# A change to a kernel

A Trainium2 kernel in raw Bass. Each change is traced through the code before it is run; then its result is given, and at the end why.

## The kernel

This version passes the check below.

~~~python
from contextlib import ExitStack
import numpy as np
import concourse.bass as bass
from concourse import mybir
F32 = mybir.dt.float32
I32 = mybir.dt.int32
ALU = mybir.AluOpType
ACT = mybir.ActivationFunctionType
P = 128
Q = 32
N_FIELDS = 32
GROUP = P // N_FIELDS
BLOCK = 128
GROUPS = BLOCK // GROUP
PAIRS = GROUPS // 2
SLOTS = 16
BATCH = 8
BATCHES = GROUPS // BATCH
PER_BATCH = BATCH // 2
XT_SLOTS = 8
QUADS = P // Q
JJ = N_FIELDS // QUADS
def build_tower(nc, table, ids, base, dense, w1, b1, w2, b2, w3, out):
    D = table.shape[1]
    DC = D // P
    B = out.shape[1]
    NB = B // BLOCK
    H1 = w1.shape[2]
    H2 = w2.shape[2]
    N1, N2 = H1 // P, H2 // P
    assert N_FIELDS == Q and GROUP == QUADS and NB * BLOCK == B
    with ExitStack() as ctx:
        def sb(name, shape, dt=F32):
            return ctx.enter_context(nc.sbuf_tensor(name, shape, dt))
        def bank(name):
            return ctx.enter_context(nc.psum_tensor(name, [P, 512], F32))
        def sem(name):
            return ctx.enter_context(nc.semaphore(name))
        ids_sb = sb("ids_sb", [P, ids.shape[1]], I32)
        base_sb = sb("base_sb", [P, 1], I32)
        row_ids = sb("row_ids", [P, ids.shape[1]], I32)
        zeros = sb("zeros", [P, P])
        ident = sb("ident", [P, P])
        rows = sb("rows", [P, SLOTS, D])
        xt = sb("xt", [P, XT_SLOTS, 2, DC, P])
        pairs = sb("pairs", [P, JJ, BLOCK])
        w1_sb = sb("w1_sb", [P, JJ, H1])
        w2_sb = sb("w2_sb", [P, N1, H2])
        w3_sb = sb("w3_sb", [P, N2])
        b1_sb = sb("b1_sb", [P, N1])
        b2_sb = sb("b2_sb", [P, N2])
        h1 = sb("h1", [P, N1, BLOCK])
        h2 = sb("h2", [P, N2, BLOCK])
        y = sb("y", [1, B])
        xt_ps = [bank(f"xt_ps{n}") for n in range(2)]
        dots_ps = [ctx.enter_context(nc.psum_tensor(f"dots_ps{n}", [P, BATCH, P], F32)) for n in range(2)]
        mlp_ps = [bank(f"mlp_ps{n}") for n in range(2)]
        ids_in = sem("ids_in")
        weights_in = sem("weights_in")
        small_in = sem("small_in")
        dense_in = sem("dense_in")
        zeros_set = sem("zeros_set")
        ident_set = sem("ident_set")
        pairs_zeroed = sem("pairs_zeroed")
        ids_ready = sem("ids_ready")
        gathered = [sem(f"gathered{n}") for n in range(SLOTS)]
        transposed = sem("transposed")
        xt_moved = sem("xt_moved")
        dots_done = sem("dots_done")
        dots_moved_dve = sem("dots_moved_dve")
        dots_moved_act = sem("dots_moved_act")
        l1_done = sem("l1_done")
        h1_ready = sem("h1_ready")
        l2_done = sem("l2_done")
        h2_ready = sem("h2_ready")
        l3_done = sem("l3_done")
        y_ready = sem("y_ready")
        stored = sem("stored")
        dense_rows = [pairs[Q * q + Q - 1:Q * q + Q, :, :] for q in range(dense.shape[1])]
        def dot_squares(n, samples):
            for s in samples:
                for q in range(QUADS):
                    col = s * Q + n * BATCH
                    yield (pairs[Q * q:Q * q + Q - 1, :, col:col + BATCH],
                           dots_ps[n % 2][Q * s:Q * s + Q - 1, :, Q * s + JJ * q:Q * s + JJ * (q + 1)]
                           .rearrange("i g j -> i j g"))
        block = ctx.enter_context(nc.Block())
        @block.sync
        def _(sp):
            sp.dma_start(ids_sb[:], ids).then_inc(ids_in, 16)
            sp.wait_ge(pairs_zeroed, 1)
            for q in range(len(dense_rows)):
                sp.dma_start(dense_rows[q], dense[0, q]).then_inc(dense_in, 16)
            for j in range(JJ):
                sp.wait_ge(gathered[2 * j], 16)
                sp.dma_start(w1_sb[:, j, :], w1[:, j, :]).then_inc(weights_in, 16)
            sp.dma_start(w2_sb[:], w2).then_inc(weights_in, 16)
            with sp.Fori(1, NB) as b:
                sp.wait_ge(l1_done, N1 * b)
                for q in range(len(dense_rows)):
                    sp.dma_start(dense_rows[q], dense[bass.ds(b, 1), q]).then_inc(dense_in, 16)
            sp.wait_ge(y_ready, NB)
            sp.dma_start(out, y[:]).then_inc(stored, 16)
            sp.wait_ge(stored, 16)
        @block.gpsimd
        def _(pool):
            nc.gpsimd.memset(zeros[:], 0.0).then_inc(zeros_set, 1)
            pool.wait_ge(zeros_set, 1)
            nc.gpsimd.affine_select(out=ident[:], in_=zeros[:], compare_op=ALU.not_equal, fill=1.0, base=0,
                                    pattern=[[-1, P]], channel_multiplier=1).then_inc(ident_set, 1)
            def gather(g, source):
                nc.gpsimd.indirect_dma_start(
                    rows[:, g % SLOTS, :], None, table,
                    bass.IndirectOffsetOnAxis(ap=source[:, g:g + 1], axis=0)).then_inc(gathered[g % SLOTS], 16)
            pool.wait_ge(ids_ready, 1)
            for g in range(NB * GROUPS):
                if g >= SLOTS and g % 2 == 0:
                    pool.wait_ge(transposed, (g - SLOTS) // 2 + 1)
                nc.gpsimd.indirect_dma_start(
                    rows[:, g % SLOTS, :], None, table,
                    bass.IndirectOffsetOnAxis(ap=row_ids[:, g:g + 1], axis=0)).then_inc(gathered[g % SLOTS], 16)
        @block.vector
        def _(dve):
            dve.wait_ge(ids_in, 32)
            nc.vector.tensor_tensor(row_ids[:], ids_sb[:], base_sb[:, 0:1].to_broadcast([P, ids.shape[1]]),
                                    ALU.add).then_inc(ids_ready, 1)
            nc.vector.memset(pairs[:], 0.0).then_inc(pairs_zeroed, 1)
            def move_batch(n):
                for to, source in dot_squares(n, range(GROUP // 2, GROUP)):
                    last = nc.vector.tensor_copy(to, source)
                last.then_inc(dots_moved_dve, 1)
            dve.wait_ge(pairs_zeroed, 1)
            for n in range(BATCHES):
                dve.wait_ge(dots_done, n + 1)
                move_batch(n)
            with dve.Fori(1, NB) as b:
                for n in range(BATCHES):
                    if n == 0:
                        dve.wait_ge(l1_done, N1 * b)
                    dve.wait_ge(dots_done, b * BATCHES + (n + 1))
                    move_batch(n)
        @block.scalar
        def _(act):
            act.dma_start(base_sb[:], base).then_inc(ids_in, 16)
            act.dma_start(b1_sb[:], b1).then_inc(small_in, 16)
            act.dma_start(b2_sb[:], b2).then_inc(small_in, 16)
            act.dma_start(w3_sb[:], w3).then_inc(small_in, 16)
            def move_xt(b, p):
                act.wait_ge(transposed, b * PAIRS + (p + 1))
                nc.scalar.copy(xt[:, p % XT_SLOTS, :, :, :].rearrange("d g c n -> d (g c n)"),
                               xt_ps[p % 2][:]).then_inc(xt_moved, 1)
            def move_batch(n):
                for to, source in dot_squares(n, range(GROUP // 2)):
                    last = nc.scalar.copy(to, source)
                last.then_inc(dots_moved_act, 1)
            def relu1(b):
                for n in range(N1):
                    act.wait_ge(l1_done, b * N1 + (n + 1))
                    nc.scalar.activation(h1[:, n, :], mlp_ps[n % 2][:, 0:BLOCK], ACT.Relu,
                                         bias=b1_sb[:, n:n + 1]).then_inc(h1_ready, 1)
            def relu2(b):
                for n in range(N2):
                    act.wait_ge(l2_done, b * N2 + (n + 1))
                    nc.scalar.activation(h2[:, n, :], mlp_ps[n % 2][:, 0:BLOCK], ACT.Relu,
                                         bias=b2_sb[:, n:n + 1]).then_inc(h2_ready, 1)
            def keep_y(b):
                act.wait_ge(l3_done, b + 1)
                nc.scalar.copy(y[:, bass.ds(b * BLOCK, BLOCK)], mlp_ps[0][0:1, 0:BLOCK]).then_inc(y_ready, 1)
            for p in range(PAIRS):
                if p >= XT_SLOTS and p % PER_BATCH == 0:
                    act.wait_ge(dots_done, (p - XT_SLOTS) // PER_BATCH + 1)
                move_xt(0, p)
                if p == PER_BATCH:
                    act.wait_ge(pairs_zeroed, 1)
                if p and p % PER_BATCH == 0:
                    act.wait_ge(dots_done, p // PER_BATCH)
                    move_batch(p // PER_BATCH - 1)
            act.wait_ge(small_in, 48)
            with act.Fori(1, NB) as b:
                for p in range(PAIRS):
                    if p % PER_BATCH == 0:
                        act.wait_ge(dots_done, b * BATCHES + ((p - XT_SLOTS) // PER_BATCH + 1))
                    move_xt(b, p)
                    if p == PER_BATCH:
                        relu1(b - 1)
                    if p % PER_BATCH == 0:
                        act.wait_ge(dots_done, b * BATCHES + p // PER_BATCH)
                        move_batch((p // PER_BATCH - 1) % BATCHES)
                    if p == PER_BATCH + 1:
                        relu2(b - 1)
                    if p == PER_BATCH + 2:
                        keep_y(b - 1)
            act.wait_ge(dots_done, NB * BATCHES)
            move_batch(BATCHES - 1)
            relu1(NB - 1)
            relu2(NB - 1)
            act.wait_ge(l3_done, NB)
            nc.scalar.copy(y[:, (NB - 1) * BLOCK:], mlp_ps[0][0:1, 0:BLOCK]).then_inc(y_ready, 1)
        @block.tensor
        def _(pe):
            def transpose_two(b, p, first):
                if not (first and p < 2):
                    pe.wait_ge(xt_moved, b * PAIRS + (p - 1))
                for g in range(2):
                    slot = (2 * p + g) % SLOTS
                    turn = (2 * p + g) // SLOTS
                    pe.wait_ge(gathered[slot], b * (16 * GROUPS // SLOTS) + 16 * (turn + 1))
                    for c in range(DC):
                        last = nc.tensor.transpose(xt_ps[p % 2][:, (g * DC + c) * P:(g * DC + c + 1) * P],
                                                   rows[:, slot, c * P:(c + 1) * P], ident[:])
                last.then_inc(transposed, 1)
            def dot_two(b, p, first):
                n = p // PER_BATCH
                pe.wait_ge(xt_moved, b * PAIRS + (p + 1))
                if p % PER_BATCH == 0 and not (first and n < 2):
                    pe.wait_ge(dots_moved_dve, b * BATCHES + (n - 1))
                    pe.wait_ge(dots_moved_act, b * BATCHES + (n - 1))
                for g in range(2):
                    at = (2 * p + g) % BATCH
                    for c in range(DC):
                        x = xt[:, p % XT_SLOTS, g, c, :]
                        last = nc.tensor.matmul(dots_ps[n % 2][:, at, :], x, x, start=(c == 0), stop=(c == DC - 1))
                if p % PER_BATCH == PER_BATCH - 1:
                    last.then_inc(dots_done, 1)
            def layer1(b):
                pe.wait_ge(dots_moved_dve, BATCHES * (b + 1))
                pe.wait_ge(dots_moved_act, BATCHES * (b + 1))
                pe.wait_ge(dense_in, 16 * len(dense_rows) * (b + 1))
                for n in range(N1):
                    if n >= 2:
                        pe.wait_ge(h1_ready, b * N1 + (n - 1))
                    for j in range(JJ):
                        last = nc.tensor.matmul(mlp_ps[n % 2][:, 0:BLOCK], w1_sb[:, j, n * P:(n + 1) * P],
                                                pairs[:, j, :], start=(j == 0), stop=(j == JJ - 1))
                    last.then_inc(l1_done, 1)
            def layer2(b):
                pe.wait_ge(h1_ready, N1 * (b + 1))
                for n in range(N2):
                    for k in range(N1):
                        last = nc.tensor.matmul(mlp_ps[n % 2][:, 0:BLOCK], w2_sb[:, k, n * P:(n + 1) * P],
                                                h1[:, k, :], start=(k == 0), stop=(k == N1 - 1))
                    last.then_inc(l2_done, 1)
            def layer3(b):
                pe.wait_ge(h2_ready, N2 * (b + 1))
                for k in range(N2):
                    last = nc.tensor.matmul(mlp_ps[0][0:1, 0:BLOCK], w3_sb[:, k:k + 1], h2[:, k, :],
                                            start=(k == 0), stop=(k == N2 - 1))
                last.then_inc(l3_done, 1)
            pe.wait_ge(ident_set, 1)
            transpose_two(0, 0, True)
            for p in range(PAIRS):
                if p + 1 < PAIRS:
                    transpose_two(0, p + 1, True)
                dot_two(0, p, True)
            pe.wait_ge(weights_in, 16 * (JJ + 1))
            pe.wait_ge(small_in, 48)
            with pe.Fori(1, NB) as b:
                transpose_two(b, 0, False)
                for p in range(PAIRS):
                    if p + 1 < PAIRS:
                        transpose_two(b, p + 1, False)
                    dot_two(b, p, False)
                    if p == PER_BATCH - 1:
                        layer1(b - 1)
                    if p == PER_BATCH:
                        layer2(b - 1)
                    if p == PER_BATCH + 1:
                        layer3(b - 1)
            pe.wait_ge(y_ready, NB - 1)
            layer1(NB - 1)
            layer2(NB - 1)
            layer3(NB - 1)
def kernel(**inputs):
    import concourse.bacc as bacc
    from concourse.bass_utils import run_bass_kernel_spmd
    a = {k: np.asarray(v) for k, v in inputs.items()}
    ids, dense = a["ids"], a["dense_ctx"]
    B, F = ids.shape
    tables = [a[f"tbl_{f}"] for f in range(F)]
    nb = B // BLOCK
    by_group = ids.reshape(nb, GROUP, GROUPS, F).transpose(1, 3, 0, 2).reshape(P, nb * GROUPS)
    base = np.cumsum([0] + [t.shape[0] for t in tables[:-1]]).astype(np.int32)
    W1 = a["W_top1"]
    H1 = W1.shape[1]
    w1 = np.zeros((QUADS, Q, JJ, H1), W1.dtype)
    iu, ju = np.triu_indices(F, k=1)
    w1[ju // JJ, iu, ju % JJ] = W1[:len(iu)]
    nd = dense.shape[1]
    w1[np.arange(nd) // JJ, Q - 1, np.arange(nd) % JJ] = W1[len(iu):]
    arrays = {
        "table": np.concatenate(tables, axis=0),
        "ids": by_group,
        "base": np.tile(base, GROUP)[:, None],
        "dense": dense.reshape(nb, BLOCK, nd // JJ, JJ).transpose(0, 2, 3, 1),
        "w1": w1.reshape(P, JJ, H1),
        "b1": a["b_top1"].reshape(-1, P).T,
        "w2": a["W_top2"].reshape(H1 // P, P, -1).transpose(1, 0, 2),
        "b2": a["b_top2"].reshape(-1, P).T,
        "w3": a["W_top3"].reshape(-1, P).T,
    }
    arrays = {k: np.ascontiguousarray(v) for k, v in arrays.items()}
    nc = bacc.Bacc("TRN2", target_bir_lowering=False, num_devices=1)
    args = [nc.dram_tensor(k, v.shape, mybir.dt.from_np(v.dtype), kind="ExternalInput").ap() for k, v in arrays.items()]
    args.append(nc.dram_tensor("out", (1, B), F32, kind="ExternalOutput").ap())
    build_tower(nc, *args)
    got = run_bass_kernel_spmd(nc, [arrays], core_ids=[0]).results[0]["out"]
    return got.reshape(B, 1)
~~~

## The check

Each version is built for the chip and then run in the instruction-level simulator with its race detector on. The run must end, and the outputs must be finite and agree with the reference within bounds. A version can fail by a data race, a semaphore race, a deadlock, NaN or inf, wrong values, a read of memory that it has not written, or a refusal by the build. The simulator fills memory that was never written with NaN and refuses most reads of bytes that still belong to an earlier tile. The race detector takes semaphore waits and drains, with what follows from them, as order. Queue order serves between TensorE's matmuls and transposes, except in the row-tile case below; on another engine it does not order a compute instruction's write after an earlier compute instruction's read, whatever the distance. It also counts as data races, when nothing orders them, two engines on one PSUM bank and 32-partition quadrant, reads included; two matmuls from different row tiles of one tiling mode into one bank and quadrant; and two Pool instructions in which different Q7 cores both read or both write the same 16 partitions, the cores being counted from each operand's start partition. A wait on an engine's compute instruction covers its earlier compute instructions. Most reads of SBUF or PSUM bytes last written under another tensor's name are refused, padding included.

## Change 1, to the kernel above

~~~diff
--- before.py
+++ after.py
@@ -3,32 +3,36 @@
 import concourse.bass as bass
 from concourse import mybir
 F32 = mybir.dt.float32
+F32R = mybir.dt.float32r
 I32 = mybir.dt.int32
 ALU = mybir.AluOpType
 ACT = mybir.ActivationFunctionType
 P = 128
 Q = 32
+QUADS = P // Q
 N_FIELDS = 32
+LOOKED_UP = 4
 GROUP = P // N_FIELDS
+BATCH = 8
+SAMPLES = BATCH * GROUP
 BLOCK = 128
-GROUPS = BLOCK // GROUP
-PAIRS = GROUPS // 2
-SLOTS = 16
-BATCH = 8
-BATCHES = GROUPS // BATCH
-PER_BATCH = BATCH // 2
-XT_SLOTS = 8
-QUADS = P // Q
+BATCHES = BLOCK // SAMPLES
+PER_GATHER = P // SAMPLES
+GATHERS = (N_FIELDS - LOOKED_UP) // PER_GATHER
+FILLS = (GATHERS + 1) // 2
+SLOTS = BATCHES * GATHERS
 JJ = N_FIELDS // QUADS
-def build_tower(nc, table, ids, base, dense, w1, b1, w2, b2, w3, out):
+RING = 8
+def build_tower(nc, table, ids, base, small_tables, small_ids, chunk_rows, dense, w1, b1, w2, b2, w3, out):
     D = table.shape[1]
     DC = D // P
     B = out.shape[1]
     NB = B // BLOCK
-    H1 = w1.shape[2]
-    H2 = w2.shape[2]
+    NM = NB * BATCHES
+    H1, H2 = w1.shape[2], w2.shape[2]
     N1, N2 = H1 // P, H2 // P
-    assert N_FIELDS == Q and GROUP == QUADS and NB * BLOCK == B
+    KR, CHUNKS = chunk_rows.shape
+    assert N_FIELDS == Q and GROUP == QUADS and DC == 2 and FILLS == BATCH // 2 and CHUNKS % 2 == 0
     with ExitStack() as ctx:
         def sb(name, shape, dt=F32):
             return ctx.enter_context(nc.sbuf_tensor(name, shape, dt))
@@ -36,13 +40,19 @@
             return ctx.enter_context(nc.psum_tensor(name, [P, 512], F32))
         def sem(name):
             return ctx.enter_context(nc.semaphore(name))
-        ids_sb = sb("ids_sb", [P, ids.shape[1]], I32)
-        base_sb = sb("base_sb", [P, 1], I32)
-        row_ids = sb("row_ids", [P, ids.shape[1]], I32)
-        zeros = sb("zeros", [P, P])
+        ids_sb = sb("ids_sb", [P, NM, GATHERS], I32)
+        base_sb = sb("base_sb", [P, GATHERS], I32)
+        row_ids = sb("row_ids", [P, NM, GATHERS], I32)
         ident = sb("ident", [P, P])
+        small_ids_sb = sb("small_ids_sb", [KR, LOOKED_UP, B], I32)
+        chunk_rows_sb = sb("chunk_rows_sb", [KR, CHUNKS])
+        small_sb = sb("small_sb", [KR, 2, CHUNKS, D])
+        high = sb("high", [KR, RING, D], F32R)
+        low = sb("low", [KR, RING, D], F32R)
+        one_hot = sb("one_hot", [KR, RING, B], F32R)
+        found = sb("found", [P, DC, B, LOOKED_UP])
         rows = sb("rows", [P, SLOTS, D])
-        xt = sb("xt", [P, XT_SLOTS, 2, DC, P])
+        xt = sb("xt", [P, 2, DC, SAMPLES, N_FIELDS])
         pairs = sb("pairs", [P, JJ, BLOCK])
         w1_sb = sb("w1_sb", [P, JJ, H1])
         w2_sb = sb("w2_sb", [P, N1, H2])
@@ -54,18 +64,29 @@
         y = sb("y", [1, B])
         xt_ps = [bank(f"xt_ps{n}") for n in range(2)]
         dots_ps = [ctx.enter_context(nc.psum_tensor(f"dots_ps{n}", [P, BATCH, P], F32)) for n in range(2)]
+        found_ps = [[dots_ps[n][:, c * 4:(c + 1) * 4, :].rearrange("p g s -> p (g s)") for c in range(DC)]
+                    for n in range(2)]
         mlp_ps = [bank(f"mlp_ps{n}") for n in range(2)]
         ids_in = sem("ids_in")
+        small_in = [sem(f"small_in{k}") for k in range(LOOKED_UP)]
+        small_ids_in = sem("small_ids_in")
         weights_in = sem("weights_in")
-        small_in = sem("small_in")
+        biases_in = sem("biases_in")
         dense_in = sem("dense_in")
-        zeros_set = sem("zeros_set")
+        ident_zeroed = sem("ident_zeroed")
         ident_set = sem("ident_set")
         pairs_zeroed = sem("pairs_zeroed")
         ids_ready = sem("ids_ready")
+        high_ready = sem("high_ready")
+        low_ready = sem("low_ready")
+        one_hot_ready = sem("one_hot_ready")
+        chunk_used = sem("chunk_used")
+        found_done = sem("found_done")
+        found_kept = sem("found_kept")
         gathered = [sem(f"gathered{n}") for n in range(SLOTS)]
         transposed = sem("transposed")
         xt_moved = sem("xt_moved")
+        found_placed = sem("found_placed")
         dots_done = sem("dots_done")
         dots_moved_dve = sem("dots_moved_dve")
         dots_moved_act = sem("dots_moved_act")
@@ -88,11 +109,16 @@
         @block.sync
         def _(sp):
             sp.dma_start(ids_sb[:], ids).then_inc(ids_in, 16)
+            sp.dma_start(chunk_rows_sb[:], chunk_rows).then_inc(small_ids_in, 16)
+            for k in range(LOOKED_UP):
+                if k >= 2:
+                    sp.wait_ge(high_ready, (k - 1) * CHUNKS // 2)
+                    sp.wait_ge(low_ready, (k - 1) * CHUNKS // 2)
+                sp.dma_start(small_sb[:, k % 2, :, :], small_tables[k]).then_inc(small_in[k], 16)
             sp.wait_ge(pairs_zeroed, 1)
             for q in range(len(dense_rows)):
                 sp.dma_start(dense_rows[q], dense[0, q]).then_inc(dense_in, 16)
             for j in range(JJ):
-                sp.wait_ge(gathered[2 * j], 16)
                 sp.dma_start(w1_sb[:, j, :], w1[:, j, :]).then_inc(weights_in, 16)
             sp.dma_start(w2_sb[:], w2).then_inc(weights_in, 16)
             with sp.Fori(1, NB) as b:
@@ -104,51 +130,99 @@
             sp.wait_ge(stored, 16)
         @block.gpsimd
         def _(pool):
-            nc.gpsimd.memset(zeros[:], 0.0).then_inc(zeros_set, 1)
-            pool.wait_ge(zeros_set, 1)
-            nc.gpsimd.affine_select(out=ident[:], in_=zeros[:], compare_op=ALU.not_equal, fill=1.0, base=0,
+            nc.gpsimd.memset(ident[:], 0.0).then_inc(ident_zeroed, 1)
+            pool.wait_ge(ident_zeroed, 1)
+            nc.gpsimd.affine_select(out=ident[:], in_=ident[:], compare_op=ALU.not_equal, fill=1.0, base=0,
                                     pattern=[[-1, P]], channel_multiplier=1).then_inc(ident_set, 1)
-            def gather(g, source):
-                nc.gpsimd.indirect_dma_start(
-                    rows[:, g % SLOTS, :], None, table,
-                    bass.IndirectOffsetOnAxis(ap=source[:, g:g + 1], axis=0)).then_inc(gathered[g % SLOTS], 16)
             pool.wait_ge(ids_ready, 1)
-            for g in range(NB * GROUPS):
-                if g >= SLOTS and g % 2 == 0:
-                    pool.wait_ge(transposed, (g - SLOTS) // 2 + 1)
-                nc.gpsimd.indirect_dma_start(
-                    rows[:, g % SLOTS, :], None, table,
-                    bass.IndirectOffsetOnAxis(ap=row_ids[:, g:g + 1], axis=0)).then_inc(gathered[g % SLOTS], 16)
+            for m in range(NM):
+                for t in range(GATHERS):
+                    slot = m % BATCHES * GATHERS + t
+                    if m >= BATCHES and t % 2 == 0:
+                        pool.wait_ge(transposed, (m - BATCHES) * FILLS + t // 2 + 1)
+                    nc.gpsimd.indirect_dma_start(
+                        rows[:, slot, :], None, table,
+                        bass.IndirectOffsetOnAxis(ap=row_ids[:, m, t:t + 1], axis=0)).then_inc(gathered[slot], 16)
         @block.vector
         def _(dve):
             dve.wait_ge(ids_in, 32)
-            nc.vector.tensor_tensor(row_ids[:], ids_sb[:], base_sb[:, 0:1].to_broadcast([P, ids.shape[1]]),
+            nc.vector.tensor_tensor(row_ids[:], ids_sb[:],
+                                    base_sb[:].rearrange("p (o t) -> p o t", o=1).to_broadcast([P, NM, GATHERS]),
                                     ALU.add).then_inc(ids_ready, 1)
             nc.vector.memset(pairs[:], 0.0).then_inc(pairs_zeroed, 1)
+            dve.wait_ge(small_ids_in, 32)
+            for i in range(LOOKED_UP * CHUNKS):
+                k, c = divmod(i, CHUNKS)
+                if i >= RING:
+                    dve.wait_ge(chunk_used, i - RING + 1)
+                nc.vector.tensor_scalar(one_hot[:, i % RING, :], small_ids_sb[:, k, :], chunk_rows_sb[:, c:c + 1],
+                                        None, ALU.is_equal).then_inc(one_hot_ready, 1)
+                if i % 2 == 1:
+                    dve.wait_ge(high_ready, (i + 1) // 2)
+                    at = (i - 1) % RING
+                    nc.vector.tensor_tensor(low[:, at:at + 2, :], small_sb[:, k % 2, c - 1:c + 1, :],
+                                            high[:, at:at + 2, :], ALU.subtract).then_inc(low_ready, 1)
+            def place_found(m, half):
+                nc.vector.tensor_copy(xt[:, half, :, :, N_FIELDS - LOOKED_UP:],
+                                      found[:, :, bass.ds(m * SAMPLES, SAMPLES), :]).then_inc(found_placed, 1)
             def move_batch(n):
                 for to, source in dot_squares(n, range(GROUP // 2, GROUP)):
                     last = nc.vector.tensor_copy(to, source)
                 last.then_inc(dots_moved_dve, 1)
+            dve.wait_ge(found_kept, LOOKED_UP)
+            place_found(0, 0)
+            place_found(1, 1)
             dve.wait_ge(pairs_zeroed, 1)
             for n in range(BATCHES):
                 dve.wait_ge(dots_done, n + 1)
+                place_found(n + 2, n % 2)
                 move_batch(n)
-            with dve.Fori(1, NB) as b:
+            with dve.Fori(1, NB - 1) as b:
                 for n in range(BATCHES):
+                    dve.wait_ge(dots_done, b * BATCHES + (n + 1))
+                    place_found(b * BATCHES + (n + 2), n % 2)
                     if n == 0:
                         dve.wait_ge(l1_done, N1 * b)
-                    dve.wait_ge(dots_done, b * BATCHES + (n + 1))
                     move_batch(n)
+            for n in range(BATCHES):
+                m = (NB - 1) * BATCHES + n
+                dve.wait_ge(dots_done, m + 1)
+                if m + 2 < NM:
+                    place_found(m + 2, n % 2)
+                if n == 0:
+                    dve.wait_ge(l1_done, N1 * (NB - 1))
+                move_batch(n)
         @block.scalar
         def _(act):
             act.dma_start(base_sb[:], base).then_inc(ids_in, 16)
-            act.dma_start(b1_sb[:], b1).then_inc(small_in, 16)
-            act.dma_start(b2_sb[:], b2).then_inc(small_in, 16)
-            act.dma_start(w3_sb[:], w3).then_inc(small_in, 16)
-            def move_xt(b, p):
-                act.wait_ge(transposed, b * PAIRS + (p + 1))
-                nc.scalar.copy(xt[:, p % XT_SLOTS, :, :, :].rearrange("d g c n -> d (g c n)"),
-                               xt_ps[p % 2][:]).then_inc(xt_moved, 1)
+            act.dma_start(small_ids_sb[:], small_ids.to_broadcast([KR, LOOKED_UP, B])).then_inc(small_ids_in, 16)
+            act.dma_start(b1_sb[:], b1).then_inc(biases_in, 16)
+            act.dma_start(b2_sb[:], b2).then_inc(biases_in, 16)
+            act.dma_start(w3_sb[:], w3).then_inc(biases_in, 16)
+            def keep_found(k):
+                act.wait_ge(found_done, k + 1)
+                for c in range(DC):
+                    last = nc.scalar.copy(found[:, c, :, k], found_ps[k % 2][c])
+                last.then_inc(found_kept, 1)
+            for k in range(LOOKED_UP):
+                act.wait_ge(small_in[k], 16)
+                for c in range(0, CHUNKS, 2):
+                    i = k * CHUNKS + c
+                    if i >= RING:
+                        act.wait_ge(chunk_used, i + 2 - RING)
+                    nc.scalar.copy(high[:, i % RING:i % RING + 2, :],
+                                   small_sb[:, k % 2, c:c + 2, :]).then_inc(high_ready, 1)
+                if k:
+                    keep_found(k - 1)
+            keep_found(LOOKED_UP - 1)
+            def move_xt(b, n, u):
+                fields = min(2, GATHERS - 2 * u) * PER_GATHER
+                at = 2 * PER_GATHER * u
+                act.wait_ge(transposed, b * BATCHES * FILLS + (n * FILLS + u + 1))
+                nc.scalar.copy(
+                    xt[:, n % 2, :, :, at:at + fields].rearrange("d c s f -> d c f s"),
+                    xt_ps[u % 2][:].rearrange("d (c f s) -> d c f s", c=DC, s=SAMPLES)[:, :, 0:fields, :]
+                ).then_inc(xt_moved, 1)
             def move_batch(n):
                 for to, source in dot_squares(n, range(GROUP // 2)):
                     last = nc.scalar.copy(to, source)
@@ -166,61 +240,78 @@
             def keep_y(b):
                 act.wait_ge(l3_done, b + 1)
                 nc.scalar.copy(y[:, bass.ds(b * BLOCK, BLOCK)], mlp_ps[0][0:1, 0:BLOCK]).then_inc(y_ready, 1)
-            for p in range(PAIRS):
-                if p >= XT_SLOTS and p % PER_BATCH == 0:
-                    act.wait_ge(dots_done, (p - XT_SLOTS) // PER_BATCH + 1)
-                move_xt(0, p)
-                if p == PER_BATCH:
-                    act.wait_ge(pairs_zeroed, 1)
-                if p and p % PER_BATCH == 0:
-                    act.wait_ge(dots_done, p // PER_BATCH)
-                    move_batch(p // PER_BATCH - 1)
-            act.wait_ge(small_in, 48)
+            act.wait_ge(biases_in, 48)
+            act.wait_ge(pairs_zeroed, 1)
+            for n in range(BATCHES):
+                for u in range(FILLS):
+                    if u == 0 and n >= 2:
+                        act.wait_ge(dots_done, n - 1)
+                    move_xt(0, n, u)
+                    if u == 0 and n >= 2:
+                        move_batch(n - 2)
             with act.Fori(1, NB) as b:
-                for p in range(PAIRS):
-                    if p % PER_BATCH == 0:
-                        act.wait_ge(dots_done, b * BATCHES + ((p - XT_SLOTS) // PER_BATCH + 1))
-                    move_xt(b, p)
-                    if p == PER_BATCH:
-                        relu1(b - 1)
-                    if p % PER_BATCH == 0:
-                        act.wait_ge(dots_done, b * BATCHES + p // PER_BATCH)
-                        move_batch((p // PER_BATCH - 1) % BATCHES)
-                    if p == PER_BATCH + 1:
-                        relu2(b - 1)
-                    if p == PER_BATCH + 2:
-                        keep_y(b - 1)
-            act.wait_ge(dots_done, NB * BATCHES)
-            move_batch(BATCHES - 1)
+                for n in range(BATCHES):
+                    for u in range(FILLS):
+                        if u == 0:
+                            act.wait_ge(dots_done, b * BATCHES + (n - 1))
+                        move_xt(b, n, u)
+                        if u == 0:
+                            move_batch((n - 2) % BATCHES)
+                        if n == 1 and u == 1:
+                            relu1(b - 1)
+                        if n == 1 and u == 2:
+                            relu2(b - 1)
+                        if n == 1 and u == 3:
+                            keep_y(b - 1)
+            for n in (BATCHES - 2, BATCHES - 1):
+                act.wait_ge(dots_done, (NB - 1) * BATCHES + n + 1)
+                move_batch(n)
             relu1(NB - 1)
             relu2(NB - 1)
             act.wait_ge(l3_done, NB)
             nc.scalar.copy(y[:, (NB - 1) * BLOCK:], mlp_ps[0][0:1, 0:BLOCK]).then_inc(y_ready, 1)
         @block.tensor
         def _(pe):
-            def transpose_two(b, p, first):
-                if not (first and p < 2):
-                    pe.wait_ge(xt_moved, b * PAIRS + (p - 1))
-                for g in range(2):
-                    slot = (2 * p + g) % SLOTS
-                    turn = (2 * p + g) // SLOTS
-                    pe.wait_ge(gathered[slot], b * (16 * GROUPS // SLOTS) + 16 * (turn + 1))
+            def look_up(k):
+                if k >= 2:
+                    pe.wait_ge(found_kept, k - 1)
+                for c in range(CHUNKS):
+                    i = k * CHUNKS + c
+                    pe.wait_ge(one_hot_ready, i + 1)
+                    if c % 2 == 0:
+                        pe.wait_ge(high_ready, i // 2 + 1)
+                        pe.wait_ge(low_ready, i // 2 + 1)
+                    for part in (high, low):
+                        for d in range(DC):
+                            last = nc.tensor.matmul(
+                                found_ps[k % 2][d], part[:, i % RING, d * P:(d + 1) * P], one_hot[:, i % RING, :],
+                                start=(c == 0 and part is high), stop=(c == CHUNKS - 1 and part is low))
+                    last.then_inc(chunk_used, 1)
+                pe.wait_ge(chunk_used, (k + 1) * CHUNKS)
+                nc.tensor.nop().then_inc(found_done, 1)
+            def fill(b, n, u):
+                if not (isinstance(b, int) and b == 0 and n == 0 and u < 2):
+                    pe.wait_ge(xt_moved, b * BATCHES * FILLS + (n * FILLS + u - 1))
+                for t in range(2 * u, min(2 * u + 2, GATHERS)):
+                    slot = n * GATHERS + t
+                    pe.wait_ge(gathered[slot], 16 * (b + 1))
                     for c in range(DC):
-                        last = nc.tensor.transpose(xt_ps[p % 2][:, (g * DC + c) * P:(g * DC + c + 1) * P],
+                        at = (2 * c + t % 2) * P
+                        last = nc.tensor.transpose(xt_ps[u % 2][:, at:at + P],
                                                    rows[:, slot, c * P:(c + 1) * P], ident[:])
                 last.then_inc(transposed, 1)
-            def dot_two(b, p, first):
-                n = p // PER_BATCH
-                pe.wait_ge(xt_moved, b * PAIRS + (p + 1))
-                if p % PER_BATCH == 0 and not (first and n < 2):
-                    pe.wait_ge(dots_moved_dve, b * BATCHES + (n - 1))
-                    pe.wait_ge(dots_moved_act, b * BATCHES + (n - 1))
-                for g in range(2):
-                    at = (2 * p + g) % BATCH
+            def dots(b, n, u):
+                if u == 0:
+                    pe.wait_ge(xt_moved, b * BATCHES * FILLS + (n + 1) * FILLS)
+                    pe.wait_ge(found_placed, b * BATCHES + (n + 1))
+                    if not (isinstance(b, int) and b == 0 and n < 2):
+                        pe.wait_ge(dots_moved_dve, b * BATCHES + (n - 1))
+                        pe.wait_ge(dots_moved_act, b * BATCHES + (n - 1))
+                for g in range(2 * u, 2 * u + 2):
                     for c in range(DC):
-                        x = xt[:, p % XT_SLOTS, g, c, :]
-                        last = nc.tensor.matmul(dots_ps[n % 2][:, at, :], x, x, start=(c == 0), stop=(c == DC - 1))
-                if p % PER_BATCH == PER_BATCH - 1:
+                        x = xt[:, n % 2, c, g * GROUP:(g + 1) * GROUP, :].rearrange("d s f -> d (s f)")
+                        last = nc.tensor.matmul(dots_ps[n % 2][:, g, :], x, x, start=(c == 0), stop=(c == DC - 1))
+                if u == FILLS - 1:
                     last.then_inc(dots_done, 1)
             def layer1(b):
                 pe.wait_ge(dots_moved_dve, BATCHES * (b + 1))
@@ -247,25 +338,35 @@
                                             start=(k == 0), stop=(k == N2 - 1))
                 last.then_inc(l3_done, 1)
             pe.wait_ge(ident_set, 1)
-            transpose_two(0, 0, True)
-            for p in range(PAIRS):
-                if p + 1 < PAIRS:
-                    transpose_two(0, p + 1, True)
-                dot_two(0, p, True)
+            fill(0, 0, 0)
+            fill(0, 0, 1)
+            for k in range(LOOKED_UP):
+                look_up(k)
+                if k in (1, 2):
+                    fill(0, 0, k + 1)
+            pe.wait_ge(found_kept, LOOKED_UP)
+            for n in range(1, BATCHES):
+                for u in range(FILLS):
+                    fill(0, n, u)
+                    dots(0, n - 1, u)
             pe.wait_ge(weights_in, 16 * (JJ + 1))
-            pe.wait_ge(small_in, 48)
+            pe.wait_ge(biases_in, 48)
             with pe.Fori(1, NB) as b:
-                transpose_two(b, 0, False)
-                for p in range(PAIRS):
-                    if p + 1 < PAIRS:
-                        transpose_two(b, p + 1, False)
-                    dot_two(b, p, False)
-                    if p == PER_BATCH - 1:
-                        layer1(b - 1)
-                    if p == PER_BATCH:
-                        layer2(b - 1)
-                    if p == PER_BATCH + 1:
-                        layer3(b - 1)
+                for u in range(FILLS):
+                    fill(b, 0, u)
+                    dots(b - 1, BATCHES - 1, u)
+                for n in range(1, BATCHES):
+                    for u in range(FILLS):
+                        fill(b, n, u)
+                        dots(b, n - 1, u)
+                        if n == 1 and u == 1:
+                            layer1(b - 1)
+                        if n == 1 and u == 2:
+                            layer2(b - 1)
+                        if n == 1 and u == 3:
+                            layer3(b - 1)
+            for u in range(FILLS):
+                dots(NB - 1, BATCHES - 1, u)
             pe.wait_ge(y_ready, NB - 1)
             layer1(NB - 1)
             layer2(NB - 1)
@@ -276,21 +377,37 @@
     a = {k: np.asarray(v) for k, v in inputs.items()}
     ids, dense = a["ids"], a["dense_ctx"]
     B, F = ids.shape
+    nb, nm = B // BLOCK, B // SAMPLES
     tables = [a[f"tbl_{f}"] for f in range(F)]
-    nb = B // BLOCK
-    by_group = ids.reshape(nb, GROUP, GROUPS, F).transpose(1, 3, 0, 2).reshape(P, nb * GROUPS)
-    base = np.cumsum([0] + [t.shape[0] for t in tables[:-1]]).astype(np.int32)
+    by_size = sorted(range(F), key=lambda f: -tables[f].shape[0])
+    order = sorted(by_size[:F - LOOKED_UP]) + sorted(by_size[F - LOOKED_UP:])
+    gathered, looked_up = order[:F - LOOKED_UP], order[F - LOOKED_UP:]
+    samples = np.arange(B).reshape(nb, GROUP, B // nb // GROUP).transpose(0, 2, 1).reshape(nm, SAMPLES)
+    ids_m = ids[samples]
+    per_gather = ids_m[:, :, gathered].reshape(nm, SAMPLES, GATHERS, PER_GATHER).transpose(3, 1, 0, 2)
+    first_row = np.cumsum([0] + [tables[f].shape[0] for f in gathered[:-1]]).astype(np.int32)
+    base = np.repeat(first_row.reshape(GATHERS, PER_GATHER).T, SAMPLES, axis=0)
+    chunks = 8
+    n_rows = tables[looked_up[0]].shape[0]
+    kr = n_rows // chunks
+    assert kr <= P and kr * chunks == n_rows and all(tables[f].shape[0] == n_rows for f in looked_up)
     W1 = a["W_top1"]
     H1 = W1.shape[1]
+    row_of = np.zeros((F, F), np.int64)
+    row_of[np.triu_indices(F, k=1)] = np.arange(F * (F - 1) // 2)
+    row_of += row_of.T
+    iu, ju = np.triu_indices(F, k=1)
     w1 = np.zeros((QUADS, Q, JJ, H1), W1.dtype)
-    iu, ju = np.triu_indices(F, k=1)
-    w1[ju // JJ, iu, ju % JJ] = W1[:len(iu)]
+    w1[ju // JJ, iu, ju % JJ] = W1[row_of[np.array(order)[iu], np.array(order)[ju]]]
     nd = dense.shape[1]
     w1[np.arange(nd) // JJ, Q - 1, np.arange(nd) % JJ] = W1[len(iu):]
     arrays = {
-        "table": np.concatenate(tables, axis=0),
-        "ids": by_group,
-        "base": np.tile(base, GROUP)[:, None],
+        "table": np.concatenate([tables[f] for f in gathered], axis=0),
+        "ids": per_gather.reshape(P, nm, GATHERS),
+        "base": base,
+        "small_tables": np.stack([tables[f].reshape(kr, chunks, -1) for f in looked_up]),
+        "small_ids": ids_m[:, :, looked_up].reshape(B, LOOKED_UP).T[None],
+        "chunk_rows": np.arange(n_rows, dtype=np.float32).reshape(kr, chunks),
         "dense": dense.reshape(nb, BLOCK, nd // JJ, JJ).transpose(0, 2, 3, 1),
         "w1": w1.reshape(P, JJ, H1),
         "b1": a["b_top1"].reshape(-1, P).T,
~~~

### Trace

1. Hunks in order.
   - Constants: BATCH=8, GROUP=4, SAMPLES=32, BATCHES=4, PER_GATHER=4, GATHERS=7, FILLS=4, SLOTS=28, RING=8, JJ=8.
   - Buffers: `high`, `low` and `one_hot` (F32R rings), `small_sb`, `found`, a new `xt` layout, `rows` with 28 slots. `zeros` is removed.
   - PSUM: `found_ps` views halves of `dots_ps`.
   - Semaphores added: `small_in[k]`, `small_ids_in`, `biases_in`, `ident_zeroed`, `high_ready`, `low_ready`, `one_hot_ready`, `chunk_used`, `found_done`, `found_kept`, `found_placed`.
   - SP: loads the small tables with a reuse wait; the `gathered` waits before w1 go.
   - Pool: identity in place, gathers per m and t.
   - DVE: one-hots, `low`, `place_found`, batch moves.
   - ACT: `high`, `keep_found`, a new `move_xt`, a new order.
   - PE: `look_up`, `fill`, `dots`, a new order.
   - Host: tables reordered, chunks = 8.

2. PSUM. `xt_ps` takes 2 banks, `dots_ps` 2 × 4 KiB = 4 banks, `mlp_ps` 2, in all 8. Each `found_ps[n][c]` is 4*128 fp32 = 2 KiB, exactly one bank. The matmul output is 512 columns wide against `one_hot[:, i % RING, :]` of width B, so B must be 512, giving NB=4 and NM=16. B is not printed. Two accumulation groups are open at once in a `look_up`, one per `d`, but in different banks, so `start=(c == 0 and part is high)` clears only its own bank. That closes the zero-region question.

3. SBUF growth. `small_sb` is 16 KiB, `high` and `low` 8 each, `one_hot` 16, `found` 16, `small_ids_sb` 8, and `rows` grows from 16 to 28. `xt` falls from 32 KiB (8*2*2*128*4 = 16384 bytes, in fact 16 KiB) to 2*2*32*32*4 = 16384 bytes, so it is unchanged. Growth is about 84 KiB. H1 and H2 are not printed, so the total cannot be formed.

4. SP reuse of `small_sb`. For k=2 it waits `high_ready` >= 4 and `low_ready` >= 4. These are the 4 ACT copies and 4 DVE subtractions of table 0, the only readers of half 0. For k=3 the values are 8 and 8. Ordered.

5. Pool in place. `affine_select(out=ident[:], in_=ident[:])` follows `pool.wait_ge(ident_zeroed, 1)`, and each core reads its own partitions. The wait closes it. On gathers, m=4, t=0 waits `transposed` >= 1, which is fill 0 of batch 0, reading slots 0 and 1. m=4, t=6 waits >= 4, the fill of slot 6. These match.

6. DVE rings. At i=8 the wait is `chunk_used` >= 1, so chunk 0's matmuls are finished before slot 0 is rewritten. At odd i=9 the wait has reached 2, covering both `low` slots 0 and 1. `low` reads `high` after `high_ready` >= (i+1)//2, and that semaphore also carries the table load, since ACT waited on `small_in[k]`. `tensor_scalar` takes an int32 input and an fp32 `[P,1]` scalar, which the Trainium skill's page on DVE scalar operands permits, each converted on load. Legal.

7. `nc.tensor.nop().then_inc(found_done, 1)`. Could the increment fire before the matmuls end? The Trainium skill's PSUM page warns that a nop waits only for dispatch. Here `pe.wait_ge(chunk_used, (k + 1) * CHUNKS)` stands in front, and `chunk_used` is attached to the last matmul of each chunk. The wait closes it.

8. PE start, run by hand. `fill(0, 0, 0)` and `fill(0, 0, 1)` skip the `xt_moved` wait because u < 2. They wait only for `gathered` slots 0 to 3 at 16. Then `look_up(0)` runs chunks 0 to 7, leaving `chunk_used`=8 and `found_done`=1. `look_up(1)` brings `chunk_used`=16 and `found_done`=2. Next comes `if k in (1, 2): fill(0, 0, k + 1)`, so k=1 gives u=2.

9. In `fill(0, 0, 2)` the guard is `not (isinstance(b, int) and b == 0 and n == 0 and u < 2)`. With u=2 it is true, so PE executes `pe.wait_ge(xt_moved, 0 + (0 + 2 - 1))`, that is `xt_moved` >= 1. Who increments it? Only `move_xt`, on ACT.

10. Does ACT reach `move_xt(0, 0, 0)` by then? ACT's order is `for k in range(LOOKED_UP):` with the `high` copies and `keep_found(k - 1)`, then `keep_found(LOOKED_UP - 1)`, then `act.wait_ge(biases_in, 48)` and `act.wait_ge(pairs_zeroed, 1)`, and only then the n, u loop that calls `move_xt`. No call stands inside the look-up loop.

11. ACT by numbers. At k=2, i=16, 18, 20, 22 wait `chunk_used` >= 10, 12, 14, 16; all are met with 16. `keep_found(1)` waits `found_done` >= 2, met. At k=3, i=24 waits `chunk_used` >= 24 + 2 - 8 = 18. PE holds it at 16, because `look_up(2)` stands behind `fill(0, 0, 2)`. ACT stops.

12. The cycle: PE waits for `xt_moved` >= 1, and ACT can give it only after `chunk_used` >= 18, which needs PE's `look_up(2)`. Even without the ring wait, `keep_found(3)` needs `found_done` >= 4, which needs `look_up(3)` on PE. Could another engine break it? DVE stops at i=24 on `chunk_used` >= 17. Pool and SP increment neither `xt_moved` nor `chunk_used`. Nothing does.

13. Remaining places. `dots(0, 0, 0)` waits `xt_moved` >= 4 and `found_placed` >= 1, and PE waits `found_kept` >= 4 before rewriting the `dots_ps` banks. `place_found(n + 2, n % 2)` follows `dots_done` >= n+1, so the half's reader is finished. ACT's move at n=2 waits `dots_done` >= 1, also enough. The w1 loads write fresh bytes, so the removed `gathered` waits protected no data. None of these comes before the stop in any case.

14. Weighing. No race or unwritten read shows before the stall. A build refusal rests only on unseen sizes. The circular wait between PE and ACT holds on every schedule, since both queues are in order and the thresholds are fixed. The forecast is a deadlock in the look-up phase, with PE at `fill(0, 0, 2)`.

Verdict before the run: it deadlocks (chance of passing: 2 in 100).

### Result

The version deadlocked.

~~~text
DeadlockException: Deadlock detected!
simulate(): machine quiescent with 25 timeline(s) still parked — deadlock:
  core 0 I-1164: parked on SemWait { wait: SyncWait { sync_type: semaphore, id: 148, ant_name: Some("xt_moved"), wait_mode: sem_ge_imm, wait_value: Some(1), wait_reg: None }, receive_overhead_ns: 12 }
  core 0 I-1797: parked on SemWait { wait: SyncWait { sync_type: semaphore, id: 153, ant_name: Some("l1_done"), wait_mode: sem_ge_reg, wait_value: None, wait_reg: Some("SP_tmp_79") }, receive_overhead_ns: 0 }
  core 0 I-205: parked on SemWait { wait: SyncWait { sync_type: semaphore, id: 147, ant_name: Some("transposed"), wait_mode: sem_ge_imm, wait_value: Some(3), wait_reg: None }, receive_overhead_ns: 8 }
  core 0 I-560: parked on SemWait { wait: SyncWait { sync_type: semaphore, id: 116, ant_name: Some("chunk_used"), wait_mode: sem_ge_imm, wait_value: Some(17), wait_reg: None }, receive_overhead_ns: 7 }
[cut]
~~~

## Trying a fix

Steps 9 to 12 found this fault: `xt_moved` 1 is PE at `fill(0, 0, 2)`, and `chunk_used` 17 is DVE at i=24. ACT's own wait for 18 likely lies in the cut part. ACT must supply two early moves, which keeps PE's interleaved fills.

~~~diff
--- before.py
+++ after.py
@@ -205,4 +205,12 @@
                     last = nc.scalar.copy(found[:, c, :, k], found_ps[k % 2][c])
                 last.then_inc(found_kept, 1)
+            def move_xt(b, n, u):
+                fields = min(2, GATHERS - 2 * u) * PER_GATHER
+                at = 2 * PER_GATHER * u
+                act.wait_ge(transposed, b * BATCHES * FILLS + (n * FILLS + u + 1))
+                nc.scalar.copy(
+                    xt[:, n % 2, :, :, at:at + fields].rearrange("d c s f -> d c f s"),
+                    xt_ps[u % 2][:].rearrange("d (c f s) -> d c f s", c=DC, s=SAMPLES)[:, :, 0:fields, :]
+                ).then_inc(xt_moved, 1)
             for k in range(LOOKED_UP):
                 act.wait_ge(small_in[k], 16)
@@ -215,13 +223,7 @@
                 if k:
                     keep_found(k - 1)
+                if k in (1, 2):
+                    move_xt(0, 0, k - 1)
             keep_found(LOOKED_UP - 1)
-            def move_xt(b, n, u):
-                fields = min(2, GATHERS - 2 * u) * PER_GATHER
-                at = 2 * PER_GATHER * u
-                act.wait_ge(transposed, b * BATCHES * FILLS + (n * FILLS + u + 1))
-                nc.scalar.copy(
-                    xt[:, n % 2, :, :, at:at + fields].rearrange("d c s f -> d c f s"),
-                    xt_ps[u % 2][:].rearrange("d (c f s) -> d c f s", c=DC, s=SAMPLES)[:, :, 0:fields, :]
-                ).then_inc(xt_moved, 1)
             def move_batch(n):
                 for to, source in dot_squares(n, range(GROUP // 2)):
@@ -244,5 +246,5 @@
             act.wait_ge(pairs_zeroed, 1)
             for n in range(BATCHES):
-                for u in range(FILLS):
+                for u in range(2 if n == 0 else 0, FILLS):
                     if u == 0 and n >= 2:
                         act.wait_ge(dots_done, n - 1)
~~~

`move_xt(0, 0, 0)` at k=1 needs only `transposed` 1, and `move_xt(0, 0, 1)` at k=2 needs 2; PE gives both before `look_up(0)`. PE's waits for `xt_moved` 1 and 2 are then met before ACT needs `look_up(2)` or `look_up(3)`. The main loop skips the two moves, so all counts and the order stay as before, and no space is added. The risk is a fault in the later phases, which have not yet run; their recounted thresholds agree. Chance of passing: 87 in 100.

The patched version passed the check.

The patched version passed, so the run confirms that the two early moves break the cycle and that no later fault showed; it was not run on a chip. The patch cures the fault and gives up nothing of the change: PE's fills stay between the look-ups, and no wait is added. The code shows no other place to mend. That ACT's wait for 18 was in the left-out lines was a guess, marked as likely; its arithmetic holds.

## Why change 1 failed

The deciding rule comes from the code: a wait on each in-order queue stands ahead of the increment that the other queue needs. The thresholds are fixed, so a chip would hang too (not run). The Trainium skill's page on debugging hangs lists unsatisfiable semaphore waits as a cause. Before the change, ACT called `move_xt(0, p)` from its first loop on, matching PE's transposes pair by pair, with no look-up phase ahead of it.

The trace in hindsight. The forecast was right. Steps 9 to 12 decided it. In step 3 the phrase that `xt` "falls from 32 KiB" is wrong: the old size is 8*2*2*128*4 = 16384 bytes, as the same sentence then corrects. Steps 2 and 3 inferred B=512, which is not printed, and left H1 and H2 open. The simulation started, so the build did not refuse this version, which settles the size doubt. Step 7's nop was correctly closed by the wait before it, and the patched version passed with that nop unchanged. Step 13's reading of the later phases agrees with that pass. Its last sentence is wrong about the w1 loads: they stand before SP's loop, and SP's parked wait on `l1_done` is inside that loop, so they were issued before the stop. The verdict does not rest on it.

To carry over. When one engine's work is interleaved with a new phase, check that no increment it waits for stands behind a wait that only its own later work can meet. Follow the first wait not exempted by the start-up guard, here u=2, to where its increment stands in the other queue.
